# A change to a kernel

A Trainium2 kernel in raw Bass. Each change is traced through the code before it is run; then its result is given, and at the end why.

## The inputs

The reference program's inputs, by name, type and shape:

~~~text
L0_attn_a_x: float32 [8, 512, 128]
L0_attn_a_Wq: float32 [128, 128]
L0_attn_a_Wk: float32 [128, 128]
L0_attn_a_Wv: float32 [128, 128]
L0_attn_a_Wo: float32 [128, 128]
L0_attn_b_W_attn: float32 [384, 128]
L0_attn_b_W_out: float32 [128, 128]
L0_ffn_Ws: float32 [128, 8]
L0_ffn_bs: float32 [8]
L0_ffn_Wg: float32 [8, 128, 344]
L0_ffn_Wu: float32 [8, 128, 344]
L0_ffn_Wd: float32 [8, 344, 128]
L1_attn_a_Wk: float32 [128, 1024]
L1_attn_a_Wv: float32 [128, 1024]
L1_attn_a_Wq: float32 [128, 1024]
L1_attn_a_Wbeta: float32 [128, 16]
L1_attn_a_Wout: float32 [1024, 128]
L1_attn_b_Wq: float32 [128, 128]
L1_attn_b_Wk: float32 [128, 128]
L1_attn_b_Wv: float32 [128, 128]
L1_attn_b_Wp: float32 [128, 128]
L1_attn_b_bp: float32 [128]
L1_attn_b_rel_embed: float32 [256, 128]
L1_ffn_gate_w: float32 [8, 128]
L1_ffn_down_w: float32 [8, 64, 128]
L1_ffn_down_b: float32 [8, 64]
L1_ffn_up_w: float32 [8, 128, 64]
L1_ffn_up_b: float32 [8, 128]
~~~

## The kernel

This version passes the check below. Parts that the changes do not touch are left out, as marked.

~~~python
from contextlib import ExitStack
import concourse.bass as bass
from concourse import mybir
F32 = mybir.dt.float32
BF16 = mybir.dt.bfloat16
ACT = mybir.ActivationFunctionType
ALU = mybir.AluOpType
AX = mybir.AxisListType
P = 128
T = 512
NT = T // P
H = 16
# ... lines 13 to 15 left out
E = 8
# ... lines 17 to 69 left out
def build(nc, a_x, a_wq, a_wk, a_wv, a_wo, b_wattn, b_wout, m_ws, m_bs, m_wg, m_wu, m_wd,
# ... lines 71 to 75 left out
    BN = d_dw.shape[1]
    KD = E * BN // P
    assert (a_x.shape[1], a_x.shape[2]) == (T, P) and r_rel.shape[0] == 2 * P and 2 * BN == P
    with ExitStack() as ctx:
# ... lines 80 to 83 left out
        ident = sb("ident", [P, P])
# ... lines 85 to 92 left out
        before = sb("before", [P, E, E])
# ... lines 94 to 115 left out
        downT = sb("downT", [P, KD, P])
        upT = sb("upT", [P, KD, P])
        down_b = sb("down_b", [P, KD])
        up_b = sb("up_b", [E, P])
# ... lines 120 to 143 left out
        NSTAGE = 3 + 1 + 4 + 2 + KD + KD
# ... lines 145 to 196 left out
        d_hids, _ = part(0, [2, KD, T])
        def gate_buffers(at):
            found = {}
            for name, shape in (("up", [2, KD, P]), ("w", [2, E]), ("wT", [2, P]), ("pooled", [1]), ("rep", [P]),
                                ("lg", [E]), ("negm", [1]), ("ex", [E]), ("z", [1]), ("gt", [E, E]), ("eq", [E, E]),
                                ("rank", [E]), ("s", [1]), ("w4", [KD])):
                found[name], at = part(at, shape)
            return found
        gates = [gate_buffers(l_top), gate_buffers(8000)]
        a_out, _ = part(20000, [NT, P])
        psum = ctx.enter_context(nc.psum_tensor("banks", [P, 8, 512], F32))
        def bank(n):
            return psum[:, n, :]
# ... lines 210 to 221 left out
        x_done = sem("layer_done")
# ... lines 223 to 255 left out
        a_y = sem("attn_out_projected")
# ... lines 257 to 317 left out
        d_hs = sem("ad_hidden")
        d_ws = sem("ad_mix")
        d_ups = sem("ad_up_scaled")
        d_wTp = sem("ad_mix_transposed")
        d_wTs = sem("ad_mix_column")
# ... lines 323 to 332 left out
        loads = [
# ... lines 334 to 339 left out
            (stage[:, 10:10 + KD, :], d_dw.rearrange("e c d -> (e c) d").rearrange("(j p) d -> p j d", p=P)),
            (stage[:, 10 + KD:10 + 2 * KD, :].rearrange("p j (e c) -> p (j e) c", e=2),
# ... lines 342 to 344 left out
            (up_b[:, :], d_ub), (down_b[:, :], d_db.rearrange("e c -> (e c)").rearrange("(k p) -> p k", p=P)),
# ... lines 346 to 365 left out
        def _(sp):
# ... lines 367 to 378 left out
            def turn(b, last):
                sp.wait_ge(x_done, 2 * CALLS - 2)
                sp.dma_start(xs[0][:, :, :], x_rows[0 if last else 2 * b + 2]).then_inc(x_in[0], 16)
                sp.dma_start(out_rows[2 * b], a_out).then_inc(x_out, 16)
                sp.wait_ge(x_done, 2 * CALLS)
# ... lines 384 to 399 left out
        def adapter_call(n):
            return n + 10 + 2 * (n // 2)
# ... lines 402 to 422 left out
        def pool_attn(eng, p):
            pool_norm(eng, attn_call(2 * p + 1))
            for c in range(JOBS):
# ... lines 426 to 430 left out
                eng.affine_select(out=v, in_=v, compare_op=ALU.is_ge, fill=0.0, base=0,
# ... lines 432 to 441 left out
        def pool_rel(eng, n):
# ... lines 443 to 452 left out
            for c in range(P // IC):
# ... lines 454 to 456 left out
                for b in (0, 4, 7, 8):
                    v = sc[:, :, b, IC * c:IC * c + IC]
                    eng.affine_select(out=v, in_=v, compare_op=ALU.is_gt, fill=0.0, base=IC * c,
                                      pattern=[[0, H], [1, IC]],
                                      channel_multiplier=-1).then_inc(r_diag, 1)
        def pool_lin(eng, n):
            eng.wait_ge(x_done, 2 * lin_call(n))
# ... lines 464 to 484 left out
        def _(eng):
            zeros = [ident, identb, mask_kq, spread_q, spread_k, mask_row, k_one, val_row] + spaced_q + padded_k
# ... lines 487 to 496 left out
            for m in (ident, identb):
                eng.affine_select(out=m[:, :], in_=m[:, :], compare_op=ALU.not_equal, fill=1.0, base=0,
                                  pattern=[[-1, P]], channel_multiplier=1).then_inc(const, 1)
            eng.affine_select(out=mask_kq[:, :], in_=mask_kq[:, :], compare_op=ALU.is_ge, fill=MASKED, base=0,
                              pattern=[[1, P]], channel_multiplier=-1).then_inc(const, 1)
            eng.affine_select(out=keep_ge[:, :], in_=keep_ge[:, :], compare_op=ALU.is_ge, fill=0.0, base=0,
                              pattern=[[-1, P]], channel_multiplier=1).then_inc(const, 1)
            eng.affine_select(out=before[:, :, :], in_=before[:, :, :], compare_op=ALU.is_gt, fill=0.0, base=0,
                              pattern=[[1, E], [-1, E]], channel_multiplier=0).then_inc(const, 1)
            n_const = 5
            for spread, of_slot in ((spread_q, Q_PART), (spread_k, K_PART)):
                for slot, x_part in enumerate(of_slot):
                    v = spread[:, x_part, :, :, slot, :]
                    eng.affine_select(out=v, in_=v, compare_op=ALU.not_equal, fill=1.0, base=0,
# ... lines 511 to 514 left out
            eng.affine_select(out=v, in_=v, compare_op=ALU.is_ge, fill=MASKED, base=0,
                              pattern=[[-1, P]], channel_multiplier=1).then_inc(const, 1)
            n_const += 1
            for hh in range(G4):
                eng.wait_ge(const, n_const)
                eng.affine_select(out=k_one[:, :], in_=k_one[:, :], compare_op=ALU.not_equal, fill=1.0,
# ... lines 521 to 523 left out
            for tab, n, width in ((head_of, H, HD), (pair_of, 2, DM)):
                eng.affine_select(out=tab[:, :], in_=tab[:, :], compare_op=ALU.is_ge, fill=0.0, base=0,
# ... lines 526 to 528 left out
                eng.affine_select(out=tab[:, :], in_=tab[:, :], compare_op=ALU.is_gt, fill=0.0, base=width,
# ... lines 530 to 535 left out
            with eng.Fori(0, B // 2) as b:
# ... lines 537 to 546 left out
                for n in range(2):
                    pool_norm(eng, adapter_call(n) + 1)
# ... lines 549 to 551 left out
                for n in range(2, 4):
                    pool_norm(eng, adapter_call(n) + 1)
# ... lines 554 to 618 left out
                for what, i in BEHIND.get(c + LEAD, []):
                    if what == "norm":
                        act_norm(eng, attn_call(2 * p + 1), row_bank((what, i)))
                    if what == "project":
                        stack(i, row_bank((what, i)))
                    if what == "out_columns":
                        out_columns(2 * p, row_bank((what, i)))
                if c == HOOK + 2:
                    act_norm(eng, moe_call(2 * p), 6)
            g = GROUPS - 1
            moe_exp(eng, 2 * p)
            group_columns(eng, 1, GROUPS * p + g, 7, s_pv, GROUPS * (p + 1))
            moe_silu(eng, 2 * p, 0)
            out_columns(2 * p + 1, 6)
        def act_moe(eng, n):
            for i in range(NTILE):
                if i >= 1 or n % 2 == 1:
                    moe_silu(eng, n, i)
                if i == 9:
                    act_norm(eng, moe_call(n) + 1, 7)
                if i == 13 and n % 2 == 0:
                    moe_exp(eng, n + 1)
        def value_bank(i):
            return (4 if i < NT else 6) + i % 2
        def act_lin(eng, n):
            eng.wait_ge(l_bz, n + 1)
            eng.activation(l_beta[:, :, :], bank(6)[:, 0:NT * H].rearrange("p (t h) -> p t h", t=NT),
                           ACT.Exp, scale=-1.0).then_inc(l_be, 1)
            def value_rows(i):
                eng.wait_ge(l_vp, NC2 * n + i + 1)
                half, t = i // NT, i % NT
                eng.activation(l_v[:, t, 512 * half:512 * half + 512], bank(value_bank(i)), ACT.Copy).then_inc(l_vr, 1)
            for i in range(2 * NC2):
                dst = (l_qT, l_kT)[i % 2][:, i // 2, :]
                eng.wait_ge(l_pq, 2 * NC2 * n + i + 1)
                eng.activation(dst, bank(i % 2), ACT.Copy).then_inc(l_qk, 1)
                if i % 2 == 0:
                    eng.wait_ge(l_qk, 2 * NC2 * n + i + 1)
                    if i >= 4:
                        eng.wait_ge(l_ss, NC2 * n + i // 2 - 1)
                    eng.activation(l_sq[:, i // 2 % 2, :], dst, ACT.Square).then_inc(l_sqr, 1)
                if i == NC2 + 3:
                    act_norm(eng, lin_call(n) + 1, 7)
            if n == 1:
                gate_exp(eng, 0)
            eng.wait_ge(l_ssk, NC2 * n + NT)
            eng.activation(l_inv[:, 1, :, 0:H // 2], l_ssum[:, 1, :, 0:H // 2], ACT.Sqrt).then_inc(l_norm, 1)
            for i in range(NT):
                value_rows(i)
            eng.wait_ge(l_ssc, n + 1)
            eng.activation(l_inv[:, 0, :, :], l_ssum[:, 0, :, :], ACT.Sqrt).then_inc(l_norm, 1)
            value_rows(NT)
            eng.wait_ge(l_ssk, NC2 * n + NC2)
            eng.activation(l_inv[:, 1, :, H // 2:H], l_ssum[:, 1, :, H // 2:H], ACT.Sqrt).then_inc(l_norm, 1)
            value_rows(NT + 1)
            def columns(c):
                eng.wait_ge(l_oT, NC2 * n + c + 1)
                eng.activation(l_kT[:, c, :], bank(6), ACT.Copy).then_inc(l_oTs, 1)
            for c in range(NC2):
                eng.wait_ge(l_stp, NC2 * n + c + 1)
                if c >= 2:
                    eng.wait_ge(l_o, NC2 * n + c - 1)
                else:
                    eng.wait_ge(l_zero, n + 1)
                for r in range(2):
                    own = slice(DM * r, DM * r + DM)
                    i = eng.activation(l_st[own, c % 2, :, own],
                                       bank(2 + c % 2)[own, 0:(NT - 1) * P].rearrange("p (u d) -> p u d", d=P)[:, :, own],
                                       ACT.Copy)
                i.then_inc(l_sts, 1)
                if c == 0:
                    value_rows(NT + 2)
                    value_rows(NT + 3)
                if c >= 2:
                    columns(c - 2)
            columns(NC2 - 2)
            columns(NC2 - 1)
        def gate_exp(eng, n):
            g = gates[n // 2]
            eng.wait_ge(d_lgs, n + 1)
# ... lines 699 to 717 stand in the diff
            act_stack(eng, n, 0, 0)
            act_stack(eng, n, 0, 1)
            for i in range(P // 8):
                q8 = slice(8 * i, 8 * i + 8)
                eng.wait_ge(r_rel_ok, 2 * (P // 8) * n + 2 * i + 2)
                v = bank((2 * i + 1) % 4).rearrange("p (i t h) -> p h t i", i=8, t=NT)
                eng.activation(sc[:, :, 1:10:4, q8], v[:, :, 1:4, :], ACT.Copy)
                eng.activation(sc[:, :, 3, q8], v[:, :, 3, :], ACT.Copy).then_inc(r_odd, 1)
                eng.wait_ge(r_even, P // 8 * n + i + 1)
                v = bank((2 * i) % 4).rearrange("p (i t h) -> p h t i", i=8, t=NT)
                eng.activation(sc[:, :, 2:7:4, q8], v[:, :, 2:4, :], ACT.Copy).then_inc(r_late, 1)
                if i % 4 == 2 and i // 2 + 1 < H // 2:
                    act_stack(eng, n, 0, i // 2 + 1)
                    act_stack(eng, n, 0, i // 2 + 2)
                if i % 4 == 0 and i > 0:
                    act_stack(eng, n, 1, i // 2)
                    act_stack(eng, n, 1, i // 2 + 1)
            def exps(h):
                eng.wait_ge(r_neg, H * n + h + 1)
                for t, _, _ in ROW_JOBS:
                    v = r_prob[:, h % RING, ROW_AT[t]:ROW_AT[t] + (t + 1) * P]
                    eng.activation(v, v, ACT.Exp, bias=r_neg_max[:, h % RING, t:t + 1]).then_inc(r_p, 1)
            def columns(h):
                own = sc[:, h, :, :].rearrange("p b i -> p (b i)")
                for j in range(3):
                    eng.wait_ge(r_pT, 3 * H * n + 3 * h + j + 1)
                    eng.activation(own[:, JOB_AT[j]:JOB_AT[j] + JOB_N[j]],
                                   bank(5 + (3 * h + j) % 2)[:, 0:JOB_N[j]], ACT.Copy).then_inc(r_pTa, 1)
            for i in range(1, PAIRS + 2):
                if i >= 2:
                    exps(2 * i - 3)
                    columns(2 * i - 4)
                if i == PAIRS + 1:
                    act_norm(eng, rel_call(n) + 1, 0)
                if i <= PAIRS:
                    exps(2 * i - 2)
                if i >= 2:
                    columns(2 * i - 3)
                if i >= 4 and i % 2 == 0:
                    group_columns(eng, n, NG * (4 + n) + i // 2 - 2, 7, a_pv, NG * n + i // 2 - 1)
            group_columns(eng, n, NG * (5 + n) - 1, 7, a_pv, NG * (n + 1))
            if n == 1:
                gate_exp(eng, 2)
            eng.wait_ge(a_oT, 4 + n + 1)
            eng.activation(xnTs[n % 2][:, :], bank(0), ACT.Copy).then_inc(a_oTs, 1)
        @block.scalar
        def _(eng):
            eng.wait_ge(weights, 6)
            act_norm(eng, 0, 6)
            eng.wait_ge(xnT_ok, 1)
            eng.nop().then_inc(ended, 1)
            eng.wait_ge(started, 1)
            with eng.Fori(0, B // 2) as b:
                act_attn(eng, 0, float(HD) ** -0.5)
                for n in range(2):
                    act_moe(eng, n)
                act_attn(eng, 1, float(P) ** -0.5)
                for n in range(2, 4):
                    act_moe(eng, n)
                for n in range(2):
                    act_lin(eng, n)
                act_adapters(eng, 0)
                for n in range(2):
                    act_rel(eng, n)
                act_adapters(eng, 2)
                eng.wait_ge(xnT_ok, CALLS)
                eng.nop().then_inc(ended, 1)
                eng.wait_ge(started, b + 2)
        def fill(eng, bk, count):
            moving = relT[:, :, :].rearrange("p a b -> p (a b)")[:, 0:T]
            for _ in range(count):
                eng.matmul(bank(bk), identb[:, :], moving, start=True, stop=True)
        def pe_norm(eng, j, bk):
            for t in range(NT):
                eng.wait_ge(xn_ok, 4 * norm_number(j) + t + 1)
                m = eng.transpose(bank(bk)[:, P * t:P * t + P], xns[j % 2][:, t, :], ident[:, :])
            m.then_inc(xn_T, 1)
        def pe_project(eng, n, w):
            xnT = xnTs[n % 2]
            eng.wait_ge(xnT_ok, rel_call(n))
# ... lines 798 to 817 left out
        def group_rows(eng, who, at, bk):
            xnT = xnTs[who]
            eng.wait_ge(a_cols, at + 1)
            for t in range(NT):
                m = eng.transpose(bank(bk)[:, P * t:P * t + P], xnT[:, P * t:P * t + P], ident[:, :])
            m.then_inc(a_rows, 1)
        def pe_out(eng, n, call, w_out, bias, bk, meanwhile):
# ... lines 825 to 827 left out
            for t in range(NT):
                m = eng.transpose(bank(bk)[:, P * t:P * t + P], xn[:, t, :], ident[:, :])
# ... lines 830 to 832 left out
            if bias is not None:
                for t in range(NT):
                    eng.matmul(out[t], ones_row, bias, start=(t % 2 == 0), stop=False, skip_group_check=True)
            eng.wait_ge(a_oTs, n + 1)
            for t in range(NT):
                m = eng.matmul(out[t], xnT[:, P * t:P * t + P], w_out, start=bias is None, stop=True,
                               skip_group_check=True)
# ... lines 840 to 846 left out
        def pe_attn(eng, p, w):
            def wait_place(entry):
# ... lines 849 to 865 left out
                elif what == "out":
                    eng.wait_ge(x_done, 2 * attn_call(2 * p) + 2)
            def project(i):
# ... lines 869 to 871 left out
                else:
# ... lines 873 to 875 left out
                    elif i >= 2 and attn_call(2 * p) > 0:
                        eng.wait_ge(x_done, 2 * attn_call(2 * p))
# ... lines 878 to 904 left out
            def max_columns(g):
# ... lines 906 to 908 left out
                for t in range(NT):
                    m = eng.transpose(bank(row_bank(("max", g)))[:, P * t:P * t + P],
                                      max_tile[:, g % 2, t, :], ident[:, :])
# ... lines 912 to 958 left out
            def out_columns():
# ... lines 960 to 962 left out
                for t in range(NT):
                    m = eng.transpose(bank(bk)[:, P * t:P * t + P], xns[0][:, t, :], ident[:, :])
# ... lines 965 to 974 left out
            def behind(what, i):
                if what == "norm":
                    wait_place((what, i))
                    pe_norm(eng, attn_call(2 * p + 1), row_bank((what, i)))
# ... lines 979 to 998 left out
            for k in range(3 * NG, JOBS + LEAD):
# ... lines 1000 to 1006 left out
                if k >= LEAD:
                    score_columns(k - LEAD)
                    if k - LEAD == HOOK:
                        eng.wait_ge(s_shift, GROUPS * (p + 1))
                        pe_norm(eng, moe_call(2 * p), 6)
# ... lines 1012 to 1049 left out
        def pe_moe(eng, n):
            def down(i):
                parts = TILES[i]
                if i == 0 and n % 2 == 0:
                    eng.wait_ge(x_done, 2 * moe_call(n))
# ... lines 1055 to 1066 left out
                for t in range(NT):
                    for e, row, rows, _ in parts:
                        m = eng.matmul(bank(expert_bank(e))[:, P * t:P * t + P],
                                       hidden[row:row + rows, i % HSLOTS, P * t:P * t + P], wd[row:row + rows, i, :],
                                       start=(t == 0 and rows == 64), stop=(i == LAST[e]), skip_group_check=True)
                if i == LAST[parts[0][0]]:
                    m.then_inc(m_y, 1)
            for i in range(NTILE):
# ... lines 1075 to 1079 left out
                if i == 9:
                    eng.wait_ge(m_acc, E * n + 1)
                    pe_norm(eng, moe_call(n) + 1, 7)
# ... lines 1083 to 1086 left out
        def pe_lin(eng, n):
# ... lines 1088 to 1105 left out
            def key_rows(i):
# ... lines 1107 to 1110 left out
                for u in range(NT):
                    m = eng.transpose(bank(2 + i % 2)[:, P * u:P * u + P],
                                      l_kT[:, NT * half + u, P * t:P * t + P], ident[:, :])
                m.then_inc(l_pn, 1)
            for i in range(2 * NC2):
# ... lines 1116 to 1119 left out
                if i == NC2:
                    eng.wait_ge(x_done, 2 * lin_call(n))
                if i == NC2 + 2:
                    pe_norm(eng, lin_call(n) + 1, 7)
# ... lines 1124 to 1138 left out
                           start=True, stop=True).then_inc(l_vp, 1)
            if n == 1:
                eng.wait_ge(xnT_ok, lin_call(n) + 1)
                gate_products(eng, 0, 7)
            for i in range(NT):
                key_rows(NT + i)
                if i == 0:
                    sum_squares(NC2 - 1)
                value_products(i)
            def scores(c):
                if c >= 1:
                    eng.wait_ge(l_wts, 2 * NC2 * n + 2 * c)
                else:
                    eng.wait_ge(l_qk, 2 * NC2 * n + 2 * NC2)
                for t in range(NT):
                    for r in range(2):
                        m = eng.matmul(bank(r)[:, P * t:P * t + P], l_kT[64 * r:64 * r + 64, c, P * t:P * t + P],
                                       l_qT[64 * r:64 * r + 64, c, P * t:P * t + P], start=True, stop=True)
                        if t == NT - 1:
                            m.then_inc(l_sc, 1)
            def states(c):
                eng.wait_ge(l_vks, NC2 * n + c + 1)
                if c >= 2:
                    eng.wait_ge(l_sts, NC2 * n + c - 1)
                else:
                    eng.wait_ge(l_kr, NC2 * n + NC2)
                for u in range(NT - 1):
                    m = eng.matmul(bank(2 + c % 2)[:, P * u:P * u + P], l_k[:, u + 1, P * c:P * c + P],
                                   l_vk[:, u + 1, P * c:P * c + P], start=True, stop=True)
                m.then_inc(l_stp, 1)
            def outputs(c):
                eng.wait_ge(l_wts, 2 * NC2 * n + 2 * c + 2)
                eng.wait_ge(l_sums, NC2 * n + c + 1)
                if c >= 2:
                    eng.wait_ge(l_ts, NC2 * n + c - 1)
                else:
                    eng.wait_ge(l_vr, NC2 * n + NT)
                for t in range(NT):
                    o = bank(4 + c % 2)[:, P * t:P * t + P]
                    for r in range(2):
                        m = eng.matmul(o[:, DM * r:DM * r + DM], l_wt[:, c % 2, r, t, :],
                                       l_vk[:, t, P * c + DM * r:P * c + DM * r + DM],
                                       start=(r == 0), stop=(t == NT - 1 and r == 1), skip_group_check=True)
                    if t < NT - 1:
                        m = eng.matmul(o, l_qT[:, c, P * t:P * t + P], l_st[:, c % 2, t, :],
                                       start=False, stop=True, skip_group_check=True)
                m.then_inc(l_o, 1)
            def transposes(c):
                eng.wait_ge(l_os, NC2 * n + c + 1)
                if c >= 1:
                    eng.wait_ge(l_oTs, NC2 * n + c)
                else:
                    eng.wait_ge(l_vr, NC2 * n + NC2)
                for t in range(NT):
                    m = eng.transpose(bank(6)[:, P * t:P * t + P], l_v[:, t, P * c:P * c + P], ident[:, :])
                m.then_inc(l_oT, 1)
            def out_rows(c):
                eng.wait_ge(l_oTs, NC2 * n + c + 1)
                if c == 0:
                    eng.wait_ge(l_vr, NC2 * n + NC2)
                for t in range(NT):
                    m = eng.matmul(bank(7)[:, P * t:P * t + P], l_kT[:, c, P * t:P * t + P], wout_l[:, c, :],
                                   start=(c == 0 and t == 0), stop=(c == NC2 - 1), skip_group_check=True)
                if c == NC2 - 1:
                    m.then_inc(l_y, 1)
            for c in range(NC2 + 3):
                if c < NC2:
                    scores(c)
                    if c < 2:
                        value_products(NT + 2 * c)
                        value_products(NT + 2 * c + 1)
                    states(c)
                if 1 <= c <= NC2:
                    outputs(c - 1)
                if c >= 3:
                    transposes(c - 3)
                if c >= 4:
                    out_rows(c - 4)
            out_rows(NC2 - 1)
        def gate_products(eng, n, bk):
# ... lines 1219 to 1263 stand in the diff
            eng.wait_ge(a_res, 2 * n + 2)
            eng.wait_ge(a_v, 4 + n + 1)
            pe_spread(eng, n, 0)
            pe_spread(eng, n, 1)
            for i in range(P // 8):
                for par in range(2):
                    k = 2 * i + par
                    if i >= 2:
                        eng.wait_ge((r_even, r_odd)[par], i - 1)
                    if i >= 2 and par == 0:
                        eng.wait_ge(r_late, P // 8 * n + i - 1)
                    c = 8 * i // IC
                    eng.wait_ge(r_qm, 12 * n + c + 1 + c // 2 + 1)
                    if c >= 1:
                        eng.wait_ge(r_qmp, 4 * n + (c + 1) // 2)
                    for q in range(8 * i, 8 * i + 8):
                        first = (P * par - q) % (2 * P)
                        for g, (rp, qp) in enumerate([(0, 0), (0, 1), (1, 0)]):
                            m = eng.matmul(bank(k % 4)[:, 64 * (q % 8):64 * (q % 8) + 64],
                                           relT[:, rp, first:first + P], q_masked[c % 2][:, qp, q % IC, :],
                                           start=(g == 0), stop=(g == 2))
                    m.then_inc(r_rel_ok, 1)
                if i % 2 == 1 and i // 2 + 2 < H // 2:
                    pe_spread(eng, n, i // 2 + 2)
            def qk(p, j):
                k = 3 * p + j
                if k >= 1:
                    eng.wait_ge(r_sum, 6 * PAIRS * n + 2 * k)
                else:
                    wait_stacked(eng, n, 0, H // 2 - 1)
                    wait_stacked(eng, n, 1, H // 2 - 1)
                    fill(eng, 7, 4)
                    eng.wait_ge(r_even, P // 8 * n + P // 8)
                    eng.wait_ge(r_late, P // 8 * n + P // 8)
                    eng.wait_ge(r_odd, P // 8 * n + P // 8)
                col = 0
                for s in R_JOBS[j]:
                    N = T - P * s
                    for r in range(2):
                        m = eng.matmul(bank(r)[:, col:col + N], stacked(k_st, 2 * p + r, slice(P * s, P * s + P)),
                                       stacked(q_st, 2 * p + r, slice(P * s, T)), start=True, stop=True)
                    col += N
                m.then_inc(r_main, 1)
            def rows(h):
                eng.wait_ge(r_sum, 6 * PAIRS * n + 6 * (h // 2 + 1))
                for i, (t, bk, col) in enumerate(ROW_JOBS):
                    if h >= 1 and i < 3:
                        eng.wait_ge(r_max, 4 * H * n + 4 * (h - 1) + (1, 2, 4)[i])
                    for s in range(t + 1):
                        m = eng.transpose(bank(bk)[:, col + P * s:col + P * s + P], sc[:, h, SLOT[(s, t)], :],
                                          ident[:, :])
                    if i != 2:
                        m.then_inc(r_sT, 1)
            def columns(h):
                for j in range(3):
                    k = 3 * h + j
                    if j == 0:
                        eng.wait_ge(r_p, 4 * H * n + 4 * (h + 1))
                    if k >= 2:
                        eng.wait_ge(r_pTa, 3 * H * n + k - 1)
                    first = JOB_AT[j] // P
                    for b in range(first, first + JOB_N[j] // P):
                        s, t = BLOCKS[b]
                        m = eng.transpose(bank(5 + k % 2)[:, P * (b - first):P * (b - first) + P],
                                          r_prob[:, h % RING, ROW_AT[t] + P * s:ROW_AT[t] + P * s + P], ident[:, :])
                    m.then_inc(r_pT, 1)
            def weigh(G):
                eng.wait_ge(r_pTa, 3 * H * n + 3 * G4 * (G + 1))
                if G >= 1:
                    eng.wait_ge(a_o, NG * (4 + n) + G)
                for s in range(NT):
                    at = SLOT[(s, s)]
                    for hh in range(G4):
                        h = G4 * G + hh
                        m = eng.matmul(bank(7)[32 * hh:32 * hh + 32, P * s:T],
                                       val_row[:, s, BELOW * h:BELOW * h + 32],
                                       sc[:, h, at:at + NT - s, :].rearrange("p b i -> p (b i)"),
                                       start=(s == 0), stop=(s == NT - 1))
                m.then_inc(a_pv, 1)
            for i in range(PAIRS + 2):
# ... lines 1344 to 1349 left out
                if i < 2:
                    fill(eng, 7, (10, 4)[i])
                if i < PAIRS:
                    qk(i, 1)
                if i < 2:
                    fill(eng, 7, (6, 4)[i])
                if i >= 2:
                    columns(2 * i - 4)
                if i == PAIRS + 1:
                    pe_norm(eng, rel_call(n) + 1, 0)
# ... lines 1360 to 1371 left out
            pe_out(eng, 4 + n, rel_call(n), w[:, 3, :], bp_row, 0, lambda: fill(eng, 3, 2))
        @block.tensor
        def _(eng):
            eng.wait_ge(loaded, 16 * len(loads))
            eng.wait_ge(const, CONSTS)
            for n in range(NSTAGE):
                m = eng.transpose(bank(n // 4)[:, P * (n % 4):P * (n % 4) + P], stage[:, n, :], ident[:, :])
                if n % 4 == 3 or n == NSTAGE - 1:
                    m.then_inc(stage_T, 1)
            eng.transpose(bank(6)[:, 0:E], stage_gate[0:E, :], ident[0:E, 0:E]).then_inc(stage_T, 1)
            eng.wait_ge(weights, 6)
            pe_norm(eng, 0, 6)
            eng.nop().then_inc(ended, 1)
            eng.wait_ge(started, 1)
            with eng.Fori(0, B // 2) as b:
# ... lines 1387 to 1399 left out
                fill(eng, 3, 6)
                eng.wait_ge(started, b + 2)
        @block.vector
        def _(eng):
# ... lines 1404 to 1410 left out
            def norm_stats(j, loaded_x=None):
                if loaded_x is not None:
                    eng.wait_ge(x_in[j % 2], loaded_x)
                else:
                    eng.wait_ge(x_done, 2 * (j - 1))
# ... lines 1416 to 1432 left out
            def add_to_x(bk, done, n):
                x = xs[n % 2]
                for i in range(2):
                    eng.wait_ge(done, 2 * n + i + 1)
                    tiles = slice(2 * i, 2 * i + 2)
                    eng.tensor_tensor(x[:, tiles, :], x[:, tiles, :],
                                      bank(bk + i)[:, 0:2 * P].rearrange("p (t d) -> p t d", t=2),
                                      ALU.add).then_inc(x_done, 1)
# ... lines 1441 to 1477 left out
            def attn(p, loaded_x=None):
# ... lines 1479 to 1503 left out
                for k in range(JOBS + 3):
# ... lines 1505 to 1517 left out
                    for entry in BEHIND.get(k, []):
# ... lines 1519 to 1521 left out
                        if entry[0] == "out":
                            eng.wait_ge(a_y, 2 * (2 * p + 1))
                            eng.tensor_tensor(xs[0][:, :, :], xs[0][:, :, :],
                                              bank(row_bank(entry)).rearrange("p (t d) -> p t d", t=NT),
                                              ALU.add).then_inc(x_done, 2)
# ... lines 1527 to 1553 left out
            def moe(n):
                x = xs[n % 2]
                def add(e):
# ... lines 1557 to 1566 left out
                    if e == E - 1:
                        eng.wait_ge(m_acc, E * (n + 1))
                        eng.nop().then_inc(x_done, 2)
# ... lines 1570 to 1590 left out
            def lin(n):
# ... lines 1592 to 1684 left out
                eng.tensor_tensor(xs[n % 2][:, :, :], xs[n % 2][:, :, :],
                                  bank(7).rearrange("p (t d) -> p t d", t=NT), ALU.add).then_inc(x_done, 2)
            def gate_pool(n):
                g = gates[n // 2]
                eng.wait_ge(xnT_ok, adapter_call(n))
# ... lines 1690 to 1692 left out
            def gate_logits(n, bk):
                g = gates[n // 2]
# ... lines 1695 to 1697 left out
            def gate_rank(n):
                g = gates[n // 2]
# ... lines 1700 to 1706 left out
            def gate_weights(n):
                g = gates[n // 2]
                w, up = g["w"][:, n % 2, :], g["up"][:, n % 2, :, :]
# ... lines 1710 to 1716 left out
                eng.tensor_scalar(w, w, g["s"][:, 0:1], None, ALU.mult).then_inc(d_ws, 1)
                eng.wait_ge(d_ws, n + 1)
# ... lines 1719 to 1721 left out
                for k in range(KD):
                    i = eng.tensor_scalar(up[:, k, :], upT[:, k, :], g["w4"][:, k:k + 1], None, ALU.mult)
                i.then_inc(d_ups, 1)
            def adapters(n, loaded_x=None):
                def add(m):
                    eng.wait_ge(d_y, m + 1)
                    eng.tensor_tensor(a_out if m == 2 else xs[m % 2][:, :, :], xs[m % 2][:, :, :],
                                      bank(4 + m % 2).rearrange("p (t d) -> p t d", t=NT), ALU.add).then_inc(x_done, 2)
                norm_stats(adapter_call(n + 1))
                norm_rows(adapter_call(n + 1))
# ... lines 1732 to 1736 left out
                norm_stats(adapter_call(n + 1) + 1, loaded_x)
                norm_rows(adapter_call(n + 1) + 1)
# ... lines 1739 to 1885 left out
~~~

## The check

Each version is built for the chip and then run in the instruction-level simulator with its race detector on. The run must end, and the outputs must be finite and agree with the reference within bounds. A version can fail by a data race, a semaphore race, a deadlock, NaN or inf, wrong values, a read of memory that it has not written, or a refusal by the build. The simulator fills memory that was never written with NaN and refuses most reads of bytes that still belong to an earlier tile.

## Change 1, to the kernel above

~~~diff
--- before.py
+++ after.py
@@ -699,19 +699,21 @@
             eng.activation(g["ex"], g["lg"], ACT.Exp, bias=g["negm"][:, 0:1],
                            accum_out=g["z"][:, 0:1]).then_inc(d_exs, 1)
         def act_adapters(eng, n):
-            def hidden_rows(m):
-                for k in range(KD):
+            def hidden_rows(m, ks):
+                for k in ks:
                     eng.wait_ge(d_dn, KD * m + k + 1)
                     eng.activation(d_hids[:, m % 2, k, :], bank(k), ACT.Gelu, bias=down_b[:, k:k + 1]).then_inc(d_hs, 1)
             def mix_column(m):
                 eng.wait_ge(d_wTp, m + 1)
                 eng.activation(gates[m // 2]["wT"][0:E, m % 2, :], bank(6)[0:E, 0:P], ACT.Copy).then_inc(d_wTs, 1)
-            hidden_rows(n)
+            hidden_rows(n, (0, 1, 2))
             mix_column(n)
+            hidden_rows(n, (3,))
             act_norm(eng, adapter_call(n + 1), 7)
             gate_exp(eng, n + 1)
-            hidden_rows(n + 1)
+            hidden_rows(n + 1, (0, 1, 2))
             mix_column(n + 1)
+            hidden_rows(n + 1, (3,))
             act_norm(eng, adapter_call(n + 1) + 1, 0)
         def act_rel(eng, n):
             act_parts(eng, n, float(HD) ** -0.5)
@@ -1219,45 +1221,51 @@
             eng.wait_ge(d_pool, n + 1)
             eng.matmul(bank(bk)[:, 0:E], gates[n // 2]["rep"], gateT[:, :], start=True, stop=True).then_inc(d_gate_ok, 1)
         def pe_adapters(eng, n):
+            def mix_column(m):
+                eng.wait_ge(d_ws, m + 1)
+                eng.transpose(bank(6)[0:E, 0:P], gates[m // 2]["w"][:, m % 2, :], ident[:, :]).then_inc(d_wTp, 1)
             def down(m):
                 eng.wait_ge(xnT_ok, adapter_call(m))
                 for k in range(KD):
                     if m == 2 and k == 1:
                         eng.wait_ge(d_lgs, m + 1)
+                    if k == KD - 1:
+                        mix_column(m)
                     eng.matmul(bank(k), downT[:, k, :], xnTs[m % 2][:, :], start=True, stop=True).then_inc(d_dn, 1)
-            def mix_column(m):
-                eng.wait_ge(d_ws, m + 1)
-                eng.transpose(bank(6)[0:E, 0:P], gates[m // 2]["w"][:, m % 2, :], ident[:, :]).then_inc(d_wTp, 1)
+            def out(m, t):
+                return bank(4 + m % 2)[:, P * t:P * t + P]
+            def up_bias(m):
+                eng.wait_ge(d_wTs, m + 1)
+                eng.wait_ge(x_done, 2 * adapter_call(n))
+                for t in range(NT):
+                    eng.matmul(out(m, t), gates[m // 2]["wT"][0:E, m % 2, :], up_b[:, :], start=(t == 0), stop=False,
+                               skip_group_check=True)
             def up(m, tiles):
-                out = [bank(4 + m % 2)[:, P * t:P * t + P] for t in range(NT)]
                 if tiles[0] == 0:
-                    eng.wait_ge(d_wTs, m + 1)
-                    for t in range(NT):
-                        eng.matmul(out[t], gates[m // 2]["wT"][0:E, m % 2, :], up_b[:, :], start=(t == 0), stop=False,
-                                   skip_group_check=True)
+                    eng.wait_ge(d_hs, KD * (m + 1))
+                    eng.wait_ge(d_ups, m + 1)
                 for t in tiles:
                     for k in range(KD):
-                        i = eng.matmul(out[t], d_hids[:, m % 2, k, P * t:P * t + P],
+                        i = eng.matmul(out(m, t), d_hids[:, m % 2, k, P * t:P * t + P],
                                        gates[m // 2]["up"][:, m % 2, k, :], start=False, stop=(k == KD - 1),
                                        skip_group_check=True)
                 if t == NT - 1:
                     i.then_inc(d_y, 1)
             down(n)
-            mix_column(n)
-            fill(eng, 5 if n == 0 else 7, 6)
+            up_bias(n)
             pe_norm(eng, adapter_call(n + 1), 7)
-            eng.wait_ge(d_hs, KD * (n + 1))
-            eng.wait_ge(d_ups, n + 1)
-            up(n, (0, 1, 2))
+            up(n, (0, 1))
             eng.wait_ge(xnT_ok, adapter_call(n + 1))
             gate_products(eng, n + 1, 7)
-            up(n, (3,))
+            up(n, (2, 3))
             down(n + 1)
-            mix_column(n + 1)
-            eng.wait_ge(d_hs, KD * (n + 2))
-            eng.wait_ge(d_ups, n + 2)
-            up(n + 1, (0, 1, 2, 3))
-            pe_norm(eng, adapter_call(n + 1) + 1, 0)
+            up_bias(n + 1)
+            up(n + 1, (0, 1))
+            if n == 0:
+                pe_norm(eng, adapter_call(n + 1) + 1, 0)
+            up(n + 1, (2, 3))
+            if n > 0:
+                pe_norm(eng, adapter_call(n + 1) + 1, 0)
         def pe_rel(eng, n, w):
             pe_project(eng, n, w)
             fill(eng, 3, 9)
~~~

### Trace

1. Hunks in order.
- ACT `hidden_rows(m, ks)`: Gelu for k = 0, 1, 2, then `mix_column`, then k = 3. Touches banks 0-3 and 6, `d_hids`, `wT`, `d_dn`, `d_hs`, `d_wTp`, `d_wTs`.
- PE `down`: `mix_column(m)` (bank 6) moves before the k = 3 matmul.
- PE `up_bias(m)`: split out of `up`, with a new wait on `x_done`. Banks 4 and 5.
- PE `up`: takes the `d_hs` and `d_ups` waits when `tiles[0] == 0`; slices come from `out(m, t)`.
- PE main order: the `fill` is gone, `up_bias(n)` precedes `pe_norm` into bank 7, tiles split (0,1)/(2,3), and for n = 0 the `pe_norm` into bank 0 goes before `up(1, (2, 3))`.

2. Counts for `d_dn` and `d_hs`. KD is 4: the ACT lists name k = 0..3. For m = 0 PE issues k = 0, 1, 2 (`d_dn` 1, 2, 3), the transpose (`d_wTp` 1), then k = 3 (`d_dn` 4). ACT waits for 1, 2, 3, then `d_wTp` 1, then 4, which is the same order. For m = 3 the values are 13, 14, 15, `d_wTp` 4, 16. `up` waits `d_hs` at KD * (m + 1): 4, 8, 12, 16, covering all four Gelus.

3. Can the transpose before k = 3 close a cycle? PE waits `d_ws` at m + 1, raised by DVE in `gate_weights`. For m = n + 1 that rests on `gate_exp(eng, n + 1)`, which stands on ACT before `hidden_rows(n + 1, ...)`. That needs `d_lgs`, fed by `gate_products(eng, n + 1, 7)`, which PE issues before `down(n + 1)`. For m = 0 and 2, `gate_exp` runs at the end of `act_lin` and `act_rel`. DVE's full order in lines 1732 to 1736 is left out, but the `d_ws` wait formerly also stood before `pe_norm`. The only work now behind it is the k = 3 matmul and its Gelu; no printed DVE line waits on `d_dn` or `d_hs`. No cycle appears.

4. Bank 6. The transpose keeps its `d_ws` wait. The old order placed only the k = 3 matmul between, and that carries no wait, so no protection disappears. For n + 1, the previous reader is ACT's copy that raises `d_wTs`; PE waits on it in `up_bias(n)`, before `down(n + 1)`. Closed there.

5. Banks 0-3 at the second `down`. The ACT readers of call n must be done. `up(n, (0, 1))` waits `d_hs` 4 * (n + 1) before `down(n + 1)`; for n = 0 that is 4, all Gelus of m = 0. For m = 2, bank 1 keeps its `d_lgs` wait at k == 1.

6. `up_bias` and banks 4 and 5. Formerly the bias matmuls came after `pe_norm`, whose `xn_ok` implied DVE had finished the previous call. Is that lost? The new line `eng.wait_ge(x_done, 2 * adapter_call(n))` gives 20 for n = 0 and 28 for n = 2 (`adapter_call` is 10, 11, 14, 15). Calls 0..9 each raise `x_done` by 2, so 20 means the DVE add of `lin(1)` is over. That add reads bank 7 after `l_y`, which follows every `outputs`, `l_os` and `l_oTs`, so DVE's reads of banks 4 and 5 are behind it. ACT's reads of banks 4 and 5 in lin raise `l_vr`, on which PE waits. At 28, `rel(0)` and `rel(1)` (calls 12, 13) have been added, and ACT's bank 5 reads there are awaited by `weigh` through `r_pTa`.

7. Can the `x_done` wait hang? `norm_stats(adapter_call(n + 1))` waits `x_done` 2 * 10 = 20 on DVE and gates the `pe_norm` that PE does next. PE therefore already needed 20 there. The increments of `x_done` printed are all on DVE, and PE waits on it in other places in the same loop, so no second source of increments enters.

8. `up_bias(n + 1)` uses bank 5 with the same threshold, 20 or 28. Between that threshold and m = n + 1 nothing uses bank 5: the old `fill` into bank 5 is gone. `add(n)` on DVE reads bank 4, a different bank. Closed by the `4 + m % 2` in `out`.

9. Accumulation. `up_bias` sets `start` at t == 0 only, then t = 1..3 overwrite on cleared bits. The Trainium skill's PSUM page says a first matmul clears its whole bank on the quadrants written. Between `up_bias(0)` (bank 4) and the last `up(0, ...)` come `pe_norm` and `gate_products`, both in bank 7; between `up_bias(1)` (bank 5) and the end of `up(1)` comes `pe_norm` in bank 0. The open groups keep their bits. Every tile gets KD products once: (0,1) then (2,3). `d_y` rises at t == 3 only.

10. Bank 7. `gate_products` writes it after `xnT_ok` for call n + 1, which ACT raises after reading the transposes. `pe_norm` into bank 7 waits `xn_ok`, which rests on `x_done` 20 or 28 and so on the bank 7 add of lin. Dropping the `fill` takes no wait with it.

11. `up_bias` reads `wT` after `d_wTs`; `up_b` is a loaded constant. `d_hids` and `up` are read only after `d_hs` and `d_ups`, by the first tile group; tile group (2,3) is later on the same queue.

12. For n = 0, `pe_norm` for call 12 before `up(1, (2, 3))`. Bank 0 was last read by ACT's Gelu of m = 1, covered by `d_hs` 8 in `up(1, (0, 1))`. `xn_ok` needs DVE's `norm_stats(12)`, which waits `x_done` 22, raised by `add(0)` after `d_y` 1; `up(0)` is complete by then. A cycle would need `add(1)` before the norm on DVE. The printed order shows `norm_stats(adapter_call(n + 1) + 1, loaded_x)` with threshold 22 rather than 24, but lines 1732 to 1736 are left out, so this is supported and not fully shown.

13. Does early `xnT_ok` for call 12 let rel buffers overwrite `d_hids` at offset 0 while `up(1, (2, 3))` reads it? ACT in `act_rel` opens with `act_parts`, left out. The projections feeding it are PE matmuls queued after `up(1, (2, 3))`, and the skill's TensorE page says matmuls complete in program order. DVE's later work would sit behind `add(1)` and `d_y`. The head of `pool_rel` is left out; its printed selects edit score blocks. No printed line shows an unguarded overwrite.

14. For n = 2, `pe_norm` stays after all of `up(3)`. `norm_stats` there waits for the loaded x, which SP issues at `x_done` 30, after `add(2)`; `d_y` 3 is already raised by then. No circular wait.

15. No printed line shows a fault. The riskiest access is the earlier bias write to banks 4 and 5, closed by the `x_done` wait in `up_bias`; next is the early norm for call 12, a possible deadlock only if hidden DVE order puts `add(1)` first. The forecast is a pass.

Verdict before the run: it passes the check (chance of passing: 86 in 100).

### Result

The version passed the check. It also gave the right result on a Trainium2 chip.

## Why change 1 passed

A near version failed with a data race:

~~~text
PsumBankConflict: PSUM bank conflict (core 0): PE WRITE(banks) and the earlier DVE READ(banks) both use PSUM bank 4, partitions 0-31, and nothing orders them: the earlier instruction is DVE instruction #1841 and engine PE is only synchronized with DVE instructions through #1834.
Prior Instruction I-12970 : DVE TensorTensor wait:S[attn_out_projected]>=11 out=[dt.float32@x_b_set:[[512, 128], [1, 256]]] in=[dt.float32@x_b_set:[[512, 128], [1, 256]], dt.float32@banks_set+2048:[[4096, 128], [1, 256]]] op=AluOpType.add  update:S[layer_done]++1
[cut]
~~~

From that version to this one:

~~~diff
--- before.py
+++ after.py
@@ -1237,4 +1237,5 @@
             def up_bias(m):
                 eng.wait_ge(d_wTs, m + 1)
+                eng.wait_ge(x_done, 2 * adapter_call(n))
                 for t in range(NT):
                     eng.matmul(out(m, t), gates[m // 2]["wT"][0:E, m % 2, :], up_b[:, :], start=(t == 0), stop=False,
~~~

The weak place is the first bias matmul of `up_bias(2)`. In the kernel before the change those matmuls stood in `up`, behind `pe_norm(eng, adapter_call(n + 1), 7)`. Its wait on `xn_ok` follows DVE's `norm_stats`, which waits for `x_done` 28, so the residual add of the last rel call was over. The change issues the bias matmuls before `pe_norm` and loses that protection.

The near version shows the loss. Its DVE TensorTensor waits `attn_out_projected` >= 11, which is `add_to_x` with n = 5 and i = 0 (2 * 5 + 1), the add after `pe_out(eng, 4 + n, ...)` for rel n = 1. It reads bank 4, and `out(2, t)` is also bank 4. PE was synchronized only through DVE #1834 and the read is #1841; the printed part of the message does not name the PE instruction, but the one added line holds back only what stands behind it on PE, and the first write to bank 4 there is the bias matmul.

The one differing line, `eng.wait_ge(x_done, 2 * adapter_call(n))`, waits for 2 * 14 = 28. Call 13's two adds raise `x_done` to 28, so both reads are finished. `up_bias(3)` into bank 5 has the same threshold.

The rule comes from the message and the Trainium skill's PSUM page: two engines on one bank and quadrant must be ordered. The near version on a chip: not run.

The trace in hindsight. The forecast was right. Step 6 decided it: it saw that the move dropped the order given by `xn_ok` and that the new `x_done` wait restores it at 20 and 28. It did not name the add of rel as a reader of bank 4, which only the message shows.

Step 3 is false in saying "`gate_exp` runs at the end of `act_lin`": the call `gate_exp(eng, 0)` stands after the first loop of `act_lin`, before all the `value_rows` and `columns` work. The conclusion there is unaffected.

Steps 3, 12 and 13 rested partly on left-out lines. The pass settles the doubt in step 12 about a deadlock from the early norm, and in step 13 the simulator reported no race.

To carry over. When matmuls move ahead of a block whose wait ordered them after another engine's read of the same PSUM bank, find that last reader in every pass of the code, here n = 0 and n = 2, and check that a remaining or new wait reaches its increment.
